# A change to a kernel

A Trainium2 kernel in raw Bass. Each change is traced through the code before it is run; then its result is given, and at the end why.

## The inputs

From the reference program:

~~~python
kernel_name = 'mk_decoder_postln_d1_seqx_r2_33f22c'
~~~

The reference program's inputs, by name, type and shape:

~~~text
x: float32 [8, 100, 512]
ctx_1024: float32 [8, 722, 512]
L0_attn_key: float32 [1024, 4, 512]
L0_attn_value: float32 [1024, 4, 512]
L0_attn_u_w: float32 [1024, 512]
L0_attn_u_b: float32 [1024]
L0_attn_v_w: float32 [1024, 512]
L0_attn_v_b: float32 [1024]
L0_attn_o_w: float32 [512, 1024]
L0_attn_o_b: float32 [512]
L0_attn_pos: float32 [8, 1023]
L0_attn_zero: float32 [8, 1]
L0_attn_neg: float32 [8, 1023]
L0_xattn_Wq: float32 [512, 512]
L0_xattn_bq: float32 [512]
L0_xattn_Wk: float32 [512, 512]
L0_xattn_bk: float32 [512]
L0_xattn_Wv: float32 [512, 512]
L0_xattn_bv: float32 [512]
L0_xattn_Wo: float32 [512, 512]
L0_xattn_bo: float32 [512]
L0_ffn_W1: float32 [8, 2048, 512]
L0_ffn_W2: float32 [8, 512, 2048]
L0_ffn_Wr: float32 [8, 512]
~~~

## The kernel

This version passes the check below. Parts that the changes do not touch are left out, as marked.

~~~python
from collections import namedtuple
import numpy as np
import concourse.bass as bass
from concourse import mybir
F32 = mybir.dt.float32
F32R = mybir.dt.float32r
I32 = mybir.dt.int32
ALU = mybir.AluOpType
ACT = mybir.ActivationFunctionType
AX = mybir.AxisListType.X
P = 128
N, L, D = 8, 100, 512
T = N * L
HT = T // 2
KD = D // P
TILES = -(-T // P)
FULL = T // P
LAST = T - FULL * P
F1 = 2 * D
MH = F1 // P
BS = P // N
AH, AD = 16, 32
HB = AH * L // 2
G4 = AH // 4
E, DFF = 8, 2048
CAPS = (240, 240, 240, 240, 240, 184, 152, 128)
# ... lines 27 to 33 stand in the diff
POS1 = MAX_OVER + 1
STEPS_OVER = -(-(T - min(CAPS)) // CE)
LATE_ROW = [(POS1 + 1) * CE + sum(CAPS[s] for s in LATE[:n]) for n in range(len(LATE))]
ROW_F = LATE_ROW[FINAL]
ROW_L = LATE_ROW[FINAL - 1]
CL = CAPS[LATE[FINAL - 1]]
# ... lines 40 to 46 stand in the diff
EPS = 1e-5
TIE = 1e-37
FIRST_RANKED = TILES - 2
WO_FROM = 3
# ... lines 51 to 54 left out
WARM_ROWS = 12
WARM_FILL = 8
WARM_DRAIN = 4
# ... lines 58 to 66 stand in the diff
FIRST = 12
ORDER = [(1, 0), (1, 1), (2, 0), (1, 2), (2, 1), (1, 3), (2, 2), (2, 3)]
PER = len(ORDER)
EXTRA = 2
FIRST_LOOP = FIRST + PER - 1
TURN = [(1, 0), (2, 3), (1, 1), (2, 0), (1, 2), (2, 1), (1, 3), (2, 2)]
LATE_PIECES = len(LATE) * PER + 1
assert FIRST % RING == 0 and PER % RING == 0
Late = namedtuple("Late", "n")
def rows(t):
    return min(P, T - t * P)
def decoder_layer(nc, x_tok, x_feat, pieces, ffn_pieces, u_b, v_b, o_b, mix_taps, bq, bk, bv_bo,
                  router_w, out):
    routed = nc.dram_tensor("routed", (ROWS, D), F32, kind="Internal").ap()
    expert_out = nc.dram_tensor("expert_out", (ROW_L + 1, D), F32, kind="Internal").ap()
    late_out = nc.dram_tensor("late_out", (CL + 1, D), F32, kind="Internal").ap()
    top = [-(-nc.sbuf_base // 64) * 64]
    def sb(name, shape, dt=F32, offset=None):
        if offset is None:
            offset = top[0]
            top[0] += -(-int(np.prod(shape[1:])) * 4 // 32) * 32
        return nc.alloc_sbuf_tensor_at(name, list(shape), dt, offset=offset)
    FEAT = KD * T * 4
# ... lines 90 to 92 left out
    region_a = top[0]
    xf_hi = sb("xf_hi", [P, KD, T], F32R)
    xf_lo = sb("xf_lo", [P, KD, T], F32R)
    region_b = top[0]
    gated0_hi = sb("gated0_hi", [P, KD, T], F32R)
    gated0_lo = sb("gated0_lo", [P, KD, T], F32R)
    region_c = top[0]
    u_feat = sb("u_feat", [P, KD, T])
    v_tok = sb("v_tok", [P, TILES, 512])
    x = sb("x", [P, TILES, D])
    gated1_hi = sb("gated1_hi", [P, KD, T], F32R, region_a)
    gated1_lo = sb("gated1_lo", [P, KD, T], F32R, region_a + FEAT)
    k_feat = sb("k_feat", [P, KD, T], F32, region_a)
    q_feat = sb("q_feat", [P, KD, T], F32, region_a + FEAT)
    x2_feat = sb("x2_feat", [P, KD, T], F32, region_a)
    squares = sb("squares", [P, TILES, D], F32, region_b)
    diag = sb("diag", [P, T], F32, region_b + TILES * D * 4)
    probs = sb("probs", [L, 2, AH * L], F32, region_b)
    probs_t = sb("probs_t", [L, 2, 2, HB], F32, region_b + 2 * AH * L * 4)
    x_f = sb("x_f", [P, KD, T], F32, region_c)
    x1_hi = sb("x1_hi", [P, KD, T], F32R, region_c)
    x1_lo = sb("x1_lo", [P, KD, T], F32R, region_c + FEAT)
    att_hi = sb("att_hi", [P, KD, T], F32R, region_c)
    att_lo = sb("att_lo", [P, KD, T], F32R, region_c + FEAT)
    moe_top = [region_a]
    def sb_moe(name, shape, dt=F32):
        o = moe_top[0]
        moe_top[0] += int(np.prod(shape[1:])) * 4
        assert moe_top[0] <= region_c
        return sb(name, shape, dt, o)
    xg = sb_moe("xg", [P, CT, D])
    xg_cat = sb_moe("xg_cat", [P, KD, 2, CMAX], F32R)
# ... lines 125 to 137 stand in the diff
    slot0 = sb("slot0", [P, TILES, CMAX], F32R, region_a + FEAT + 2 * TILES * D * 4)
    assert region_a + FEAT + (2 * D + CMAX) * TILES * 4 <= region_c
    v_bias_at = top[0]
    v_bias = sb("v_bias", [P, F1])
    att_bias = sb("att_bias", [P, 2, D], F32, v_bias_at)
    mix_at = top[0]
    mix = sb("mix", [P, MH, P])
    v_att = sb("v_att", [L, 2, D], F32, mix_at)
    o_bias = sb("o_bias", [P, D])
    ident = sb("ident", [P, P])
# ... lines 148 to 150 left out
    before = sb("before", [P, P])
    scale_row = sb("scale_row", [P, T])
    scale_col = sb("scale_col", [P, TILES])
    causal = sb("causal", [L, L])
    zeros = sb("zeros", [P, D])
# ... lines 156 to 183 left out
    slots = sb("slots", [P, CMAX])
# ... lines 185 to 195 left out
    assert top[0] <= nc.sbuf_usable_end, top[0]
    router_top = [region_c]
    def sb_router(name, shape, dt=F32):
        o = router_top[0]
        router_top[0] += -(-int(np.prod(shape[1:])) * 4 // 32) * 32
        assert router_top[0] <= region_c + 2 * FEAT
        return sb(name, shape, dt, o)
# ... lines 203 to 237 left out
    in1 = sb_router("in1", [P, TILES])
    in2 = sb_router("in2", [P, TILES])
    late1 = sb_router("late1", [P, TILES])
# ... lines 241 to 247 stand in the diff
    bank = nc.alloc_psum_tensor("bank", [P, 8, 512], F32)
    def sem(name):
        return nc.alloc_semaphore(name)
# ... lines 251 to 286 left out
    g1_mm, cross_out, h_sum = early_late("g1_mm"), early_late("cross_out"), early_late("h_sum")
    h_act, h_split_hi, h_split = early_late("h_act"), early_late("h_split_hi"), early_late("h_split")
    g2_mm, y_read, y_out = early_late("g2_mm"), early_late("y_read"), early_late("y_out")
    filled, loop_turned, early_out = sem("filled"), sem("loop_turned"), sem("early_out")
# ... lines 291 to 297 stand in the diff
    mean3, ssq_done, std3, rstd3_done, out_done = (sem(s) for s in
                                                   ("mean3", "ssq_done", "std3", "rstd3_done", "out_done"))
# ... lines 300 to 303 left out
    X_PARTS = [(slice(k, k + 1), slice(0, HT)) for k in range(KD)]
    X_PARTS += [(slice(0, KD), slice(HT, 5 * P)), (slice(0, KD), slice(5 * P, T))]
    V0_PART = [slice(512 * k, 512 * (k + 1)) for k in range(KD)]
# ... lines 307 to 319 left out
    def is_first(g):
        return isinstance(g, int) and g == 0
    def after(g):
        return Late(g.n + 1) if isinstance(g, Late) else g + 1
    def cap(g):
        return CAPS[LATE[g.n]] if isinstance(g, Late) else CE
    def parts(c):
        n = -(-c // P)
        return [(s, s * c // n, c // n) for s in range(n)]
    def held(g, behind=0):
        return isinstance(g, Late) and g.n - behind in HELD
    def rows_bank(g):
        return 0 if held(g, 1) else 6
    def signal(pair, g, shift=0):
        return pair[1] if isinstance(g, Late) and g.n >= shift else pair[0]
    def counted(pair, g, per, k, blocks, shift=0):
        if not isinstance(g, Late):
# ... lines 337 to 339 left out
    def piece_slot(g, j):
        return (FIRST + ORDER.index(TURN[j])) % RING if is_first(g) else (FIRST_LOOP + j) % RING
    def piece_count(early, late, g, j, blocks):
        if is_first(g):
            return early, FIRST + ORDER.index(TURN[j]) + 1
        if not isinstance(g, Late):
            return early, g * PER + (FIRST_LOOP - PER + j + 1)
        v = g.n * PER + j - AHEAD + 1
        return (late, v) if v > 0 else (early, blocks * PER + (FIRST_LOOP - PER + AHEAD + v))
    def piece_loaded(g, j):
        slot = piece_slot(g, j)
        if isinstance(g, Late):
            return w_in_late[slot], 16 * ((g.n * PER + j - AHEAD) // RING + 1)
        return w_in[slot], g * (16 * PER // RING) + 16 * ((FIRST_LOOP - PER + j) // RING + 1)
    def step_behind(g, j, blocks):
        which, q = TURN[(j - 1) % PER]
# ... lines 356 to 362 left out
    def rows_out(n):
        return 16 * sum(len(parts(CAPS[LATE[m - 1]] if m else CE)) for m in range(n + 1))
    bc = lambda ap, shape: ap.broadcast_to(list(shape))
    def apart(c):
        return cross[:].rearrange("p b t c -> p (b t c)")[:, 0:KD * c].rearrange("p (j c) -> p j c", j=KD)
    def features(c):
        return y_sb[:].rearrange("p s d -> p (s d)")[:, 0:KD * c].rearrange("p (j c) -> p j c", j=KD)
    def heads8(a, n, r):
        return a[:, n % 2, r * HB:(r + 1) * HB].rearrange("l (h s) -> l h s", s=L)
    with nc.Block() as block:
        @block.sync
        def _(sp):
# ... lines 375 to 379 left out
            def load_x(c):
                ks, cols = X_PARTS[c]
                sp.dma_start(x_f[:, ks, cols], x_feat[:, ks, cols]).then_inc(xt_in[c], 16)
# ... lines 383 to 387 left out
            sp.dma_start(x[0:LAST, FULL, :], x_tok[FULL * P:T]).then_inc(x_in, 16)
# ... lines 389 to 401 left out
            for r0 in range(0, ROWS, P):
                sp.dma_start(routed[r0:r0 + P], zeros[:]).then_inc(zeroed, 16)
# ... lines 404 to 414 left out
            def source(j, mine, behind):
                which, q = TURN[j]
                expert = behind if (which, q) == (2, 3) else mine
                at = ORDER.index((which, q))
# ... lines 419 to 421 left out
            def load_ahead(g, j, from_):
                slot = piece_slot(g, j)
                sp.wait_ge(*piece_count(w_lo, w_lo_late, g, j - RING, blocks))
                sp.dma_start(raw[slot][:], from_).then_inc((w_in_late if isinstance(g, Late) else w_in)[slot], 16)
            def expert_at(pos):
                at = of_block[0:1, pos:pos + 1] if isinstance(pos, int) else of_block[0:1, bass.ds(pos, 1)]
# ... lines 428 to 430 left out
            sp.dma_start(expert_out[ROW_L:ROW_L + 1], zeros[0:1, :]).then_inc(y_out[0], 16)
            sp.dma_start(late_out[CL:CL + 1], zeros[0:1, :]).then_inc(filled, 16)
            for r0 in range(0, POS1 * CE, P):
                sp.dma_start(expert_out[r0:r0 + P], zeros[:]).then_inc(filled, 16)
# ... lines 435 to 458 left out
            for t in range(TILES):
                if t in ON_POOL:
                    sp.wait_ge(out_ready_pool, ON_POOL.index(t) + 1)
# ... lines 462 to 466 left out
        def _(pool):
            pool.memset(ident[:], 0.0).then_inc(consts, 1)
# ... lines 469 to 487 left out
            pool.affine_select(out=valid[:, :, 0], in_=valid[:, :, 0], compare_op=ALU.is_ge, fill=0.0,
                               base=T - 1, pattern=[[-P, TILES]], channel_multiplier=-1).then_inc(consts, 1)
# ... lines 490 to 495 left out
            for s in range(E):
                pool.memset(sizes[:, 0, :, s:s + 1], float(CAPS[s])).then_inc(consts, 1)
# ... lines 498 to 508 left out
            for r, ts in ((P, slice(0, FULL)), (LAST, slice(FULL, TILES))):
                a = x[0:r, ts, :]
                pool.tensor_tensor(a, a, bc(att_bias[0:r, 1:2, :], a.shape), ALU.add).then_inc(res2, 1)
            for n in range(N):
                for r in range(2):
                    pool.wait_ge(s_max, 2 * n + r + 1)
                    s = heads8(probs, n, r)
                    pool.tensor_tensor(s, s, bc(row_max[:, n % 2, 8 * r:8 * r + 8].unsqueeze(2), [L, 8, L]),
                                       ALU.subtract).then_inc(s_sub, 1)
# ... lines 518 to 523 left out
            for i in (FIRST, FIRST + 1):
                pool.wait_ge(w_hi, i + 1)
                pool.tensor_tensor(wlo[i % RING][:], raw[i % RING][:], whi[i % RING][:].bitcast(F32), ALU.subtract)\
# ... lines 527 to 535 left out
            def gather(g):
                pool.wait_ge(*counted(xgt_mm, g, 2, 0, blocks, 1))
                if isinstance(g, Late) and g.n == 1:
                    pool.sem_inc(loop_turned, 1)
                    pool.wait_ge(loop_turned, 1)
                for s, r0, r in parts(cap(g)):
                    at = LATE_ROW[g.n] if isinstance(g, Late) else position(g, blocks) * CE
                    pool.dma_start(xg[0:r, s, :], routed[bass.ds(at + r0, r)]).then_inc(signal(xg_in, g, 1), 16)
# ... lines 544 to 548 left out
            for n in range(1, len(LATE)):
                gather(Late(n))
            pool.wait_ge(y_out[0], blocks * 32 - 16)
            pool.sem_inc(early_out, 1)
            pool.wait_ge(early_out, 1)
            pool.wait_ge(y_out[1], rows_out(FINAL - 1))
            for i, (t, c) in enumerate(PICKS):
                if i == 2 * TILES:
# ... lines 557 to 563 stand in the diff
                    out=pick_buf[i % NPICK][0:rows(t), :], out_offset=None, in_=late_out if c == 2 else expert_out,
                    in_offset=bass.IndirectOffsetOnAxis(ap=(from1, from2, from_l)[c][0:rows(t), t:t + 1], axis=0))\
                    .then_inc(pick_in[i % NPICK], 16)
# ... lines 567 to 572 left out
        def _(act):
            def split_hi(i):
# ... lines 575 to 577 left out
                act.activation(whi[i % RING][:], raw[i % RING][:], ACT.Copy).then_inc(w_hi, 1)
            def x_hi(c):
                ks, cols = X_PARTS[c]
                act.wait_ge(xt_in[c], 16)
                act.activation(xf_hi[:, ks, cols], x_f[:, ks, cols], ACT.Copy).then_inc(xf_hi_done, 1)
            def v_silu(g, t):
                act.wait_ge(v_biased, TILES * g + (V_ORDER.index(t) if g == 0 else t) + 1)
# ... lines 585 to 590 left out
            def gated_hi(g, j):
                act.wait_ge(y_gated, 4 * g + j + 1)
                act.activation((gated1_hi if g else gated0_hi)[:, j, :], u_feat[:, j, :], ACT.Copy)\
                   .then_inc(y_hi, 1)
            for k in range(KD):
                x_hi(k)
                act.wait_ge(v0_in[k] if k < KD - 1 else w_in[0], 16)
                act.activation(whi[0][:, V0_PART[k]], raw[0][:, V0_PART[k]], ACT.Copy).then_inc(v0_hi if k < KD - 1 else w_hi, 1)
# ... lines 599 to 607 left out
            act.activation(scale_col[:], scale_col[:], ACT.Sqrt, scale=1.0 / D)\
# ... lines 609 to 615 left out
            for hf in range(2):
                act.wait_ge(scale_mm, hf + 1)
                act.activation(scale_row[:, hf * HT:(hf + 1) * HT], bank[:, 3 + hf, 0:HT], ACT.Copy)\
# ... lines 619 to 654 left out
            for i in range(8):
                kq(i)
                if i < TILES:
                    r = rows(i)
                    act.wait_ge(x1t_mm, i + 1)
                    act.activation(x1_hi[:, :, i * P:i * P + r],
                                   bank[:, 4 + i % 2, :].rearrange("p (k c) -> p k c", k=KD)[:, :, 0:r],
                                   ACT.Copy).then_inc(x1t_hi, 1)
# ... lines 663 to 671 left out
            def turned(n, r):
# ... lines 673 to 676 left out
                act.activation(probs_t[:, n % 2, r, :].rearrange("s (j c) -> s j c", j=2),
                               bank[0:L, b:b + 2, 0:G4 * L], ACT.Copy).then_inc(pt_done, 1)
# ... lines 679 to 688 left out
            for n in range(N):
# ... lines 690 to 696 left out
                if WO_FROM <= n < WO_FROM + 4:
                    cols = slice((n - WO_FROM) * 512, (n - WO_FROM + 1) * 512)
                    act.wait_ge(w_in[WO % RING], 16 * (WO // RING + 1))
                    act.wait_ge(*released(WO - RING))
                    part = act.activation(whi[WO % RING][:, cols], raw[WO % RING][:, cols], ACT.Copy)
                    if n == WO_FROM + 3:
                        part.then_inc(w_hi, 1)
            split_hi(FIRST)
            split_hi(FIRST + 1)
            def x2_out_of_psum(t):
                r = rows(t)
                act.wait_ge(x2t_mm, t + 1)
                act.activation(x2_feat[:, :, t * P:t * P + r],
                               bank[:, 4 + t % 2, :].rearrange("p (k c) -> p k c", k=KD)[:, :, 0:r],
                               ACT.Copy).then_inc(x2t_done, 1)
# ... lines 712 to 716 left out
            def x2_high(t):
                act.activation(x2_hi[0:rows(t), t, :], x[0:rows(t), t, :], ACT.Copy).then_inc(x2_hi_done, 1)
# ... lines 719 to 742 left out
            def cross_half(g, q, b):
                p, c = 2 * q + b, cap(g)
                act.wait_ge(*counted(g1_mm, g, 8, p + 1, blocks))
                if p >= 2 or not is_first(g):
                    act.wait_ge(*counted(h_sum, g, 8, p - 1, blocks))
                if held(g, 1) and p == 2:
                    act.wait_ge(y_read[1], g.n + 1)
                act.activation(cross[:, b, :, 0:c], bank[:, 2 * b:2 * b + 2, c:2 * c], ACT.Copy)\
                   .then_inc(signal(cross_out, g), 1)
            def hidden_silu(g, q, b):
                act.wait_ge(*counted(h_sum, g, 8, 2 * q + b + 1, blocks))
                a = hidden[:, q % 2, 2 * b:2 * b + 2, 0:cap(g)]
                act.activation(a, a, ACT.Silu).then_inc(signal(h_act, g), 1)
            def results_behind(g):
                late = isinstance(g, Late)
                n = len(parts(CAPS[LATE[g.n - 1]] if late and g.n else CE))
                read, stored = y_read[late], y_out[late]
                if late and g.n:
                    act.wait_ge(stored, rows_out(g.n - 1))
                else:
                    act.wait_ge(y_out[0], (blocks if late else g) * 32 - 16)
                act.wait_ge(*counted(g2_mm, g, 4, 0, blocks))
                if held(g, 1):
                    c = CAPS[LATE[g.n - 1]]
                    act.wait_ge(*counted(h_sum, g, 8, 2, blocks))
                    act.activation(apart(c), bank[:, 4:4 + KD, c:2 * c], ACT.Copy).then_inc(y_apart, 1)
                    return
                act.activation(y_sb[:, 0:n, :], bank[:, 4:4 + n, :], ACT.Copy).then_inc(read, 1)
                act.wait_ge(read, g.n + 1 if late else g)
                results_out(g)
            def results_turned(g):
                i = HELD.index(g.n - 1) + 1
                act.wait_ge(y_turned, i)
                act.activation(y_sb[:], bank[:, 6:8, :], ACT.Copy).then_inc(y_back, 1)
                act.wait_ge(y_back, i)
                results_out(g)
            def results_out(g):
                late = isinstance(g, Late)
                stored = y_out[late]
                if late:
                    at = LATE_ROW[g.n - 1] if g.n else POS1 * CE
                else:
                    at = (position(g, blocks) - 1) * CE
                to, at = (late_out, 0) if late and g.n == FINAL else (expert_out, at)
                for s, r0, r in parts(CAPS[LATE[g.n - 1]] if late and g.n else CE):
                    act.dma_start(to[bass.ds(at + r0, r)], y_sb[0:r, s, :]).then_inc(stored, 16)
            def stream_hi(i):
                act.wait_ge(w_in[i % RING], 16 * (i // RING + 1))
                act.wait_ge(*released(i - RING))
                act.activation(whi[i % RING][:], raw[i % RING][:], ACT.Copy).then_inc(w_hi, 1)
            def hi_ahead(g, j):
                if is_first(g):
                    stream_hi(FIRST + ORDER.index(TURN[j]) + AHEAD)
                    return
                slot = piece_slot(g, j + AHEAD)
                act.wait_ge(*piece_loaded(g, j + AHEAD))
                act.wait_ge(*step_behind(g, j, blocks))
                act.activation(whi[slot][:], raw[slot][:], ACT.Copy)\
                   .then_inc(w_hi_late if isinstance(g, Late) else w_hi, 1)
            def units(g, q, turn=False):
# ... lines 803 to 805 left out
                if turn:
                    xg_halves(after(g))
                hidden_silu(g, q, 1)
            def short_units(g, q, turn=False):
                c = cap(g)
                cross_half(g, q, 0)
                cross_half(g, q, 1)
                if turn:
                    xg_halves(after(g))
                hidden_silu(g, q, 0)
                hidden_silu(g, q, 1)
                act.wait_ge(*counted(h_act, g, 8, 2 * q + 2, blocks))
# ... lines 818 to 827 stand in the diff
                units(g, 0)
                if not is_first(g):
# ... lines 830 to 832 left out
                units(g, 1)
                if held(g, 1):
# ... lines 835 to 845 stand in the diff
                    hi_ahead(g, 6)
                    hidden_silu(g, 3, 0)
# ... lines 848 to 850 left out
                else:
                    hi_ahead(g, 6)
                    units(g, 3, turn=True)
                hi_ahead(g, 7)
            def short_block(g, final=False):
                hi_ahead(g, 0)
                short_units(g, 0)
# ... lines 858 to 860 left out
                short_units(g, 1)
                hi_ahead(g, 3)
# ... lines 863 to 872 stand in the diff
            block_of(0)
            act.wait_ge(filled, POS1 * CE // P * 16 + 16)
# ... lines 875 to 877 left out
            for n in range(FINAL):
                if n in SHORT:
                    short_block(Late(n))
                else:
# ... lines 882 to 900 stand in the diff
                act.activation(pick_buf[t][0:r, :], x[0:r, t, :], ACT.Square, bias=less_mean[0:r, t:t + 1],
                               accum_out=ssq3[0:r, t:t + 1]).then_inc(ssq_done, 1)
                act.wait_ge(ssq_done, t + 1)
                act.activation(std3_col[0:r, t:t + 1], ssq3[0:r, t:t + 1], ACT.Sqrt, scale=1.0 / D,
                               bias=eps_col[0:r, :]).then_inc(std3, 1)
        @block.vector
        def _(dve):
# ... lines 908 to 912 left out
            def f(ap):
                return ap.bitcast(F32)
            def split_lo(i):
                dve.wait_ge(w_hi, i + 1)
                dve.tensor_tensor(wlo[i % RING][:], raw[i % RING][:], f(whi[i % RING][:]), ALU.subtract)\
                   .then_inc(w_lo, 1)
            def x_lo(c):
                ks, cols = X_PARTS[c]
                dve.wait_ge(xf_hi_done, c + 1)
                dve.tensor_tensor(xf_lo[:, ks, cols], x_f[:, ks, cols], f(xf_hi[:, ks, cols]), ALU.subtract)\
# ... lines 923 to 931 left out
            def u_scale(g, n):
                j, hf = n // 2, n % 2
                cols = slice(hf * HT, (hf + 1) * HT)
# ... lines 935 to 937 left out
                dve.tensor_tensor(u_feat[:, j, cols], bank[:, n % 4, 0:HT], scale_row[:, cols], ALU.mult)\
                   .then_inc(u_scaled, 1)
            def gate(g, j):
# ... lines 941 to 944 left out
                for b_, c0 in ((a, 0), (a + 1, 512)):
                    u = u_feat[:, j, c0:min(c0 + 512, T)]
# ... lines 947 to 949 left out
                dve.tensor_tensor(lo[:, j, :], u_feat[:, j, :], f(hi[:, j, :]), ALU.subtract).then_inc(y_lo, 1)
            for k in range(KD):
                x_lo(k)
                dve.wait_ge(*((v0_hi, k + 1) if k < KD - 1 else (w_hi, 1)))
                dve.tensor_tensor(wlo[0][:, V0_PART[k]], raw[0][:, V0_PART[k]], f(whi[0][:, V0_PART[k]]), ALU.subtract)\
# ... lines 955 to 961 left out
            for t in range(TILES):
                r = rows(t)
                ins = dve.tensor_scalar(diag[:, t * P:t * P + r], ident[:, 0:r], scale_col[:, t:t + 1], None, ALU.mult)
# ... lines 965 to 1004 left out
            def norm_apply(t, std_done, done):
# ... lines 1006 to 1008 left out
                dve.tensor_scalar(x[0:r, t, :], x[0:r, t, :], mv[0:r, b, 0:1], rstd[0:r, b:b + 1],
                                  ALU.subtract, ALU.mult).then_inc(done, 1)
# ... lines 1011 to 1030 left out
            for t in range(TILES):
# ... lines 1032 to 1035 left out
                dve.tensor_tensor(x1_lo[:, :, t * P:t * P + r],
                                  bank[:, 4 + t % 2, :].rearrange("p (k c) -> p k c", k=KD)[:, :, 0:r],
                                  f(x1_hi[:, :, t * P:t * P + r]), ALU.subtract).then_inc(x1t_lo, 1)
# ... lines 1039 to 1063 left out
            def attended_lo(n):
                dve.wait_ge(at_hi, n + 1)
                mine = lambda a: a[:].rearrange("p k (l n) -> p k l n", n=N)[:, :, :, n]
                dve.tensor_tensor(mine(att_lo), bank[:, 7, 0:KD * L].rearrange("p (k c) -> p k c", k=KD),
                                  f(mine(att_hi)), ALU.subtract).then_inc(at_lo, 1)
# ... lines 1069 to 1136 left out
            def first_low(b):
                c = CAPS[0]
                dve.wait_ge(xgt_hi[0], b + 1)
                dve.tensor_tensor(xg_cat[:, 2 * b:2 * b + 2, 1, 0:c],
                                  bank[:, 6 + b, 0:2 * c].rearrange("p (k c) -> p k c", k=2),
                                  f(xg_cat[:, 2 * b:2 * b + 2, 0, 0:c]), ALU.subtract).then_inc(xgt_lo[0], 1)
# ... lines 1143 to 1168 left out
            dve.tensor_tensor(t_a[:], logits[:], col(r_col), ALU.subtract).then_inc(lg_shift, 1)
# ... lines 1170 to 1229 left out
            def stream_lo(i):
                dve.wait_ge(w_hi, i + 1)
                dve.tensor_tensor(wlo[i % RING][:], raw[i % RING][:], f(whi[i % RING][:]), ALU.subtract)\
                   .then_inc(w_lo, 1)
            def lo_ahead(g, j):
                if is_first(g):
                    stream_lo(FIRST + ORDER.index(TURN[j]) + AHEAD)
                    return
                slot = piece_slot(g, j + AHEAD)
                dve.wait_ge(*piece_count(w_hi, w_hi_late, g, j + AHEAD, blocks))
                dve.tensor_tensor(wlo[slot][:], raw[slot][:], f(whi[slot][:]), ALU.subtract)\
                   .then_inc(w_lo_late if isinstance(g, Late) else w_lo, 1)
            def xg_halves(g):
                c = cap(g)
                for b in range(2):
                    dve.wait_ge(*counted(xgt_hi, g, 2, b + 1, blocks, 1))
                    dve.tensor_tensor(xg_cat[:, 2 * b:2 * b + 2, 1, 0:c],
                                      bank[:, rows_bank(g) + b, 0:2 * c].rearrange("p (k c) -> p k c", k=2),
                                      f(xg_cat[:, 2 * b:2 * b + 2, 0, 0:c]), ALU.subtract)\
                       .then_inc(signal(xgt_lo, g, 1), 1)
            def hidden_sum(g, q, b):
                c = cap(g)
                dve.wait_ge(*counted(cross_out, g, 8, 2 * q + b + 1, blocks))
                dve.tensor_tensor(hidden[:, q % 2, 2 * b:2 * b + 2, 0:c], bank[:, 2 * b:2 * b + 2, 0:c],
                                  cross[:, b, :, 0:c], ALU.add).then_inc(signal(h_sum, g), 1)
            def hidden_halves(g, q):
# ... lines 1256 to 1261 left out
                dve.tensor_tensor(h_lo[:, half, :, 0:c], hidden[:, half, :, 0:c], f(h_hi[:, half, :, 0:c]),
                                  ALU.subtract).then_inc(signal(h_split, g), 1)
            def units(g, q, turn=False):
                hidden_sum(g, q, 0)
                hidden_sum(g, q, 1)
# ... lines 1267 to 1272 stand in the diff
                    r = rows(t)
                    dve.wait_ge(pick_in[i % NPICK], 16 * (i // NPICK + 1))
                    if c:
                        dve.wait_ge(share_done, i)
                    dve.scalar_tensor_tensor(x[0:r, t, :], pick_buf[i % NPICK][0:r, :],
                                             (gate1, gate2, gate_l)[c][0:r, t:t + 1],
                                             x[0:r, t, :], ALU.mult, ALU.add).then_inc(share_done, 1)
            def where_late():
                for at, late, past in ((at1, late1, past1), (at2, late2, past2)):
                    dve.tensor_scalar(late[:], at[:], float(ROW_L), None, ALU.is_ge)
                    dve.tensor_scalar(past[:], at[:], float(ROW_F), None, ALU.is_lt)
# ... lines 1284 to 1286 left out
                dve.scalar_tensor_tensor(past1[:], at1[:], float(ROW_L + CL), late1[:], ALU.subtract, ALU.mult)
                dve.scalar_tensor_tensor(past2[:], at2[:], float(ROW_L + CL), late2[:], ALU.subtract, ALU.mult)
# ... lines 1289 to 1292 left out
            def final_holders():
                for t in range(TILES):
                    last = dve.tensor_scalar(holders[:, t, :], slots[:, 0:CF], place_f[:, t:t + 1], None, ALU.is_equal)
                last.then_inc(holders_done, 1)
            def block_of(g, extra=None):
                lo_ahead(g, 0)
                units(g, 0)
# ... lines 1300 to 1308 stand in the diff
                if extra:
                    extra()
                lo_ahead(g, 4)
                units(g, 2)
                if held(g):
                    hidden_sum(g, 3, 0)
                    lo_ahead(g, 5)
                    hidden_sum(g, 3, 1)
# ... lines 1317 to 1319 left out
                else:
                    lo_ahead(g, 5)
                    lo_ahead(g, 6)
                    units(g, 3, turn=True)
                lo_ahead(g, 7)
            def short_sums(g, q):
                hidden_sum(g, q, 0)
                hidden_sum(g, q, 1)
            def short_low(g, q):
                half, c = q % 2, cap(g)
                dve.wait_ge(*counted(h_split_hi, g, 4, q + 1, blocks))
                dve.tensor_tensor(h_lo[:, half, :, 0:c], hidden[:, half, :, 0:c], f(h_hi[:, half, :, 0:c]),
                                  ALU.subtract).then_inc(signal(h_split, g), 1)
            def short_block(g):
                lo_ahead(g, 0)
                short_sums(g, 0)
                short_low(g, 0)
                lo_ahead(g, 1)
                short_sums(g, 1)
                lo_ahead(g, 2)
                short_low(g, 1)
                lo_ahead(g, 3)
# ... lines 1342 to 1357 stand in the diff
                lo_ahead(g, 4)
                hidden_sum(g, 2, 0)
                add_shares(0, 1)
                hidden_sum(g, 2, 1)
                add_shares(1, 2)
# ... lines 1363 to 1365 left out
                hidden_sum(g, 3, 0)
                add_shares(2, 3)
                hidden_sum(g, 3, 1)
                xg_halves(after(g))
# ... lines 1370 to 1383 stand in the diff
                short_sums(g, 0)
                add_shares(6, 8)
                short_low(g, 0)
                lo_ahead(g, 1)
                add_shares(8, 10)
                short_sums(g, 1)
                lo_ahead(g, 2)
                short_low(g, 1)
                add_shares(10, 12)
                lo_ahead(g, 3)
                add_shares(12, 14)
                short_sums(g, 2)
                lo_ahead(g, 4)
                short_low(g, 2)
                lo_ahead(g, 5)
                add_shares(14, 16)
# ... lines 1400 to 1416 stand in the diff
            block_of(0, where_final)
            blocks = dve.value_load(n_over_blocks[0:1, 0:1], min_val=0, max_val=MAX_OVER) + 2
            with dve.Fori(1, blocks) as g:
                block_of(g)
            for n in range(FINAL):
                if n in SHORT:
                    short_block(Late(n))
                elif n == FINAL - 1:
                    gathering_block(Late(n))
                else:
                    block_of(Late(n), {0: final_holders, 1: where_late}.get(n))
            final_block(Late(FINAL))
# ... lines 1429 to 1432 left out
            def added_final(t):
                r = rows(t)
                dve.wait_ge(add_mm, t + 1)
                return step(dve.scalar_tensor_tensor(x[0:r, t, :], bank[0:r, OUT_BANK[t], :], gate_f[0:r, t:t + 1],
                                                     x[0:r, t, :], ALU.mult, ALU.add, accum_out=sum3[0:r, t:t + 1]))
            def mean_taken(t, added):
                r = rows(t)
                dve.wait_ge(dve_step, added)
                dve.tensor_scalar(less_mean[0:r, t:t + 1], sum3[0:r, t:t + 1], -1.0 / D, None, ALU.mult).then_inc(mean3, 1)
# ... lines 1442 to 1463 left out
        def _(pe):
# ... lines 1465 to 1467 left out
            def mm3(o, a, b, first, last):
                pe.matmul(o, a[0], b[0], start=first, stop=False)
                pe.matmul(o, a[0], b[1], start=False, stop=False)
                return pe.matmul(o, a[1], b[0], start=False, stop=last)
# ... lines 1472 to 1514 left out
            def keep_warm(b, n):
                for _ in range(n):
                    pe.matmul(bank[:, b, 0:P], ones[:], ones[:], start=True, stop=True)
# ... lines 1518 to 1544 left out
            for n in range(8):
                if n < 3:
                    pe.wait_ge(v_biased, V_ORDER.index(4 + n) + 1)
# ... lines 1548 to 1625 left out
            def scores(n):
                cols = slice(n * L, (n + 1) * L)
                for r in range(2):
                    if n >= 1:
                        pe.wait_ge(s_read, 2 * n + r - 1)
                    for g in range(G4):
                        for j in range(2 * r, 2 * r + 2):
                            part = slice(AD * j, AD * (j + 1))
# ... lines 1634 to 1721 left out
            for t in range(TILES - 3, TILES):
                x2_transpose(t)
                route(t - 1)
                if t == TILES - 2:
                    pe.wait_ge(r2_done, 4)
                    keep_warm(3, WARM_LAST)
            route(TILES - 1)
            pe.wait_ge(r2_done, TILES)
            keep_warm(3, WARM_RANK)
# ... lines 1731 to 1737 left out
            keep_warm(3, WARM_SLOT)
            blocks = None
            def through_w1(g, q):
                j = TURN.index((1, q))
                slot = piece_slot(g, j)
# ... lines 1743 to 1746 left out
                w_h, w_l = wh(slot)
                for ft in range(4):
                    p = 2 * q + ft // 2
                    if ft % 2 == 0 and (p >= 2 or not is_first(g)):
                        pe.wait_ge(*counted(h_sum, g, 8, p - 1, blocks))
# ... lines 1752 to 1766 left out
            def through_w2(g, q, slot, c):
                w = wh(slot)
                for s, r0, r in parts(c):
                    for ft in range(4):
                        mm = mm3(bank[0:r, 4 + s, :], [a[:, q % 2, ft, r0:r0 + r] for a in (h_hi, h_lo)],
                                 [a[:, ft, :] for a in w], q == 0 and ft == 0, q == 3 and ft == 3)
                return mm
            def own_w2(g, q):
                j = TURN.index((2, q))
                pe.wait_ge(*piece_count(w_lo, w_lo_late, g, j, blocks))
                pe.wait_ge(*counted(h_split, g, 4, q + 1, blocks))
                if q == 0 and is_first(g):
# ... lines 1779 to 1789 stand in the diff
                    dj = slice(j * P, (j + 1) * P)
                    def w_low(ft):
                        pe.matmul(o[:, 0:c], w_l[:, ft, dj], h_hi[:, q % 2, ft, 0:c], start=False, stop=False)
                    for ft in range(4):
                        last = ft == 3
                        if last:
                            w_low(ft)
                        mm = pe.matmul(o.rearrange("p (x c) -> p x c", x=2), w_h[:, ft, dj],
# ... lines 1798 to 1822 stand in the diff
                pe.wait_ge(*counted(h_split, g, 4, 0, blocks))
                if held(g, 1):
                    feat_w2(3, piece_slot(g, 1), c).then_inc(g2_mm[1], 1)
                else:
                    through_w2(g, 3, piece_slot(g, 1), c).then_inc(signal(g2_mm, g, 1), 1)
            def results_turned(g):
                c = CAPS[LATE[g.n - 1]]
                pe.wait_ge(y_read[1], g.n + 1)
                for s, r0, r in parts(c):
                    for j in range(KD):
                        mm = pe.transpose(bank[0:r, 6 + s, j * P:(j + 1) * P], features(c)[:, j, r0:r0 + r], ident[:])
# ... lines 1834 to 1847 left out
            def turn_rows(g):
                c = cap(g)
                if isinstance(g, Late):
# ... lines 1851 to 1853 left out
                if held(g, 1):
                    pe.wait_ge(h_sum[1], 8 * g.n - 1)
                for b in range(2):
                    pe.wait_ge(*counted(xgt_lo, g, 2, b - 1, blocks, 1))
                    for k in range(2 * b, 2 * b + 2):
                        for s, r0, r in parts(c):
                            at = (k % 2) * c + r0
# ... lines 1861 to 1873 stand in the diff
                if not is_first(g):
                    last_w2_behind(g)
                through_w1(g, 1)
                if held(g, 1):
# ... lines 1878 to 1894 stand in the diff
            keep_warm(4, WARM_ROWS)
            block_of(0)
            blocks = pe.value_load(n_over_blocks[0:1, 0:1], min_val=0, max_val=MAX_OVER) + 2
            with pe.Fori(1, blocks) as g:
                block_of(g)
            for n in range(len(LATE)):
# ... lines 1901 to 1925 stand in the diff
           L0_ffn_W2, L0_ffn_Wr):
    import concourse.bacc as bacc
# ... lines 1928 to 1933 left out
    xt = x.transpose(1, 0, 2).reshape(T, D)
    u_w, v_w, o_w = np.asarray(L0_attn_u_w), np.asarray(L0_attn_v_w), np.asarray(L0_attn_o_w)
    ctx = np.asarray(ctx_1024)[:, :L].reshape(T, D)
# ... lines 1937 to 1943 left out
    w2 = np.asarray(L0_ffn_W2).reshape(E, D, 4, 4, P).transpose(0, 2, 4, 3, 1).reshape(E, 4, P, 2048)
    ffn = np.stack([(w1 if which == 1 else w2)[:, q] for which, q in ORDER], 1).reshape(E * PER, P, 2048)
# ... lines 1946 to 1949 left out
    def col(b):
        return np.asarray(b).reshape(-1, P).T
# ... lines 1952 to 1961 left out
    out = nc.dram_tensor("out", (T, D), F32, kind="ExternalOutput").ap()
    decoder_layer(nc, *args, out)
    result = run_bass_kernel_spmd(nc, [arrays], core_ids=[0])
    return result.results[0]["out"].reshape(L, N, D).transpose(1, 0, 2)
~~~

## The check

Each version is built for the chip and then run in the instruction-level simulator with its race detector on. The run must end, and the outputs must be finite and agree with the reference within bounds. A version can fail by a data race, a semaphore race, a deadlock, NaN or inf, wrong values, a read of memory that it has not written, or a refusal by the build. The simulator fills memory that was never written with NaN and refuses most reads of bytes that still belong to an earlier tile.

## Change 1, to the kernel above

~~~diff
--- before.py
+++ after.py
@@ -27,7 +27,7 @@
 CMAX = CAPS[0]
 CT = -(-CMAX // P)
 CE = CAPS[1]
-LATE = (2, 5, 3, 7, 4, 6)
+LATE = (2, 5, 3, 6, 4, 7)
 FINAL = len(LATE) - 1
 CF = CAPS[LATE[FINAL]]
 MAX_OVER = 7
@@ -40,7 +40,7 @@
 OFF = [0, POS1 * CE] + [LATE_ROW[LATE.index(s)] for s in range(2, E)]
 assert POS1 * CE % P == 0
 ROWS = -(-(ROW_F + CF) // P) * P
-HF = CF // 2
+assert CF <= P
 AHEAD = 3
 NPICK = 9
 RING = 4
@@ -58,9 +58,9 @@
 WARM_TURNED = 4
 WARM_SPLIT = 3
 SHARE_IN = 2
-HELD = (1,)
+HELD = (1, 3)
 SHORT = (3,)
-OUT_BANK = (4, 5, 6, 7, 0, 1, 2)
+OUT_BANK = (5, 6, 7, 0, 1, 2, 3)
 ON_POOL = (0, 2, 4)
 MASKED = -1e30
 V0, U0, U1, V1, O0, O1, WK, CTX0, CTX1, WQ, WV, WO = range(12)
@@ -125,13 +125,10 @@
     hidden = sb_moe("hidden", [P, 2, 4, CMAX])
     h_cat = sb_moe("h_cat", [P, 2, 2, 4, CMAX], F32R)
     h_hi, h_lo = h_cat[:, 0], h_cat[:, 1]
-    y_feat = sb("y_feat", [P, KD, CF], F32, moe_top[0] - 3 * 2 * 4 * CMAX * 4)
-    y_cross = sb("y_cross", [P, KD, CF], F32, moe_top[0])
-    assert KD * CF <= 4 * CMAX
     cross = sb_moe("cross", [P, 2, 2, CMAX])
     y_sb = sb_moe("y_sb", [P, CT, D])
-    final_hi = sb("final_hi", [P, 2, D], F32R, moe_top[0] - 4 * CT * D)
-    final_lo = sb("final_lo", [P, 2, D], F32R, region_a)
+    final_hi = sb("final_hi", [P, D], F32R, moe_top[0] - 4 * CT * D)
+    final_lo = sb("final_lo", [P, D], F32R, region_a)
     pick_buf = [sb_moe(f"pick{i}", [P, D]) for i in range(4)]
     x2_hi = sb("x2_hi", [P, TILES, D], F32R, region_a + FEAT)
     x2_lo = sb("x2_lo", [P, TILES, D], F32R, region_a + FEAT + TILES * D * 4)
@@ -241,7 +238,7 @@
     late2 = sb_router("late2", [P, TILES])
     past1 = sb_router("past1", [P, TILES])
     past2 = sb_router("past2", [P, TILES])
-    share_t = sb_router("share_t", [P, 2, T], F32R)
+    share_t = sb_router("share_t", [P, T], F32R)
     holders_at = router_top[0]
     pick_buf += [sb_router(f"pick{i}", [P, D]) for i in range(4, NPICK)]
     holders = sb("holders", [P, TILES, CF], F32, holders_at)
@@ -291,7 +288,7 @@
     holders_done, share_mm, share_out_done = sem("holders_done"), sem("share_mm"), sem("share_out_done")
     share_done, final_read, final_split, add_mm = (sem(s) for s in
                                                    ("share_done", "final_read", "final_split", "add_mm"))
-    yt_mm, yt_crossed, yt_done, final_turned = (sem(s) for s in ("yt_mm", "yt_crossed", "yt_done", "final_turned"))
+    final_mm = sem("final_mm")
     pick_in = [sem(f"pick_in{i}") for i in range(NPICK)]
     PICKS = [(t, c) for t in range(TILES) for c in range(2)] + [(t, 2) for t in range(TILES)]
     norm2, y_apart, y_turned, y_back = sem("norm2"), sem("y_apart"), sem("y_turned"), sem("y_back")
@@ -557,7 +554,7 @@
                     pool.wait_ge(y_out[1], rows_out(FINAL))
                     pool.wait_ge(filled, POS1 * CE // P * 16 + 16)
                 if i == 4:
-                    pool.wait_ge(share_mm, 2)
+                    pool.wait_ge(share_mm, 1)
                 if i >= NPICK:
                     pool.wait_ge(share_done, i - NPICK + 1)
                 pool.indirect_dma_start(
@@ -818,10 +815,9 @@
                 act.wait_ge(*counted(g2_mm, g, 4, q - 1, blocks))
                 act.activation(h_hi[:, q % 2, :, 0:c], hidden[:, q % 2, :, 0:c], ACT.Copy)\
                    .then_inc(signal(h_split_hi, g), 1)
-            def share_out(part):
-                act.wait_ge(share_mm, part + 1)
-                k = HF
-                act.activation(share_t[0:k, part, :], bank[0:k, 6:8, :].rearrange("p b c -> p (b c)")[:, 0:T], ACT.Copy)\
+            def share_out():
+                act.wait_ge(share_mm, 1)
+                act.activation(share_t[0:CF, :], bank[0:CF, 6:8, :].rearrange("p b c -> p (b c)")[:, 0:T], ACT.Copy)\
                    .then_inc(share_out_done, 1)
             def block_of(g, share=False):
                 hi_ahead(g, 0)
@@ -835,11 +831,9 @@
                     results_turned(g)
                 hi_ahead(g, 3)
                 if share:
-                    share_out(0)
+                    share_out()
                 hi_ahead(g, 4)
                 units(g, 2)
-                if share:
-                    share_out(1)
                 hi_ahead(g, 5)
                 if held(g):
                     cross_half(g, 3, 0)
@@ -863,10 +857,9 @@
                 hi_ahead(g, 4)
                 short_units(g, 2)
                 hi_ahead(g, 5)
+                short_units(g, 3, turn=not final)
                 if not final:
                     hi_ahead(g, 6)
-                short_units(g, 3, turn=not final)
-                if not final:
                     hi_ahead(g, 7)
             xg_halves(0)
             stream_hi(FIRST + 2)
@@ -882,19 +875,13 @@
                     block_of(Late(n), n == SHARE_IN)
             short_block(Late(FINAL), final=True)
             def final_high(j):
-                act.wait_ge(final_turned, j + 1)
-                if j == 0:
-                    act.wait_ge(y_out[1], rows_out(FINAL))
-                b = 2 * (j % 2)
-                act.activation(final_hi[0:HF, :, j * P:(j + 1) * P], bank[0:HF, b:b + 2, 0:P], ACT.Copy).then_inc(final_read, 1)
+                cols = slice(j * D // 2, (j + 1) * D // 2)
+                act.wait_ge(final_mm, 1)
+                act.activation(final_hi[0:CF, cols], bank[0:CF, 4, cols], ACT.Copy).then_inc(final_read, 1)
             act.activation(std3_col[:, 0:1], eps_col[:], ACT.Sqrt)
-            act.wait_ge(h_sum[1], 8 * len(LATE))
-            for j in range(KD):
-                act.wait_ge(yt_mm, j + 1)
-                act.activation(y_cross[:, j, :], bank[:, 4 + j, CF:2 * CF], ACT.Copy).then_inc(yt_crossed, 1)
-                if j:
-                    final_high(j - 1)
-            final_high(KD - 1)
+            act.wait_ge(y_out[1], rows_out(FINAL))
+            final_high(0)
+            final_high(1)
             for t in range(TILES):
                 r = rows(t)
                 act.wait_ge(mean3, t + 1)
@@ -1267,6 +1254,10 @@
                 if turn:
                     xg_halves(after(g))
                 hidden_halves(g, q)
+            def results_summed(g):
+                c = CAPS[LATE[g.n - 1]]
+                dve.wait_ge(y_apart, HELD.index(g.n - 1) + 1)
+                dve.tensor_tensor(features(c), bank[:, 4:4 + KD, 0:c], apart(c), ALU.add).then_inc(y_read[1], 1)
             def add_shares(i0, i1):
                 for i in range(i0, i1):
                     t, c = PICKS[i]
@@ -1300,9 +1291,7 @@
                 if not is_first(g):
                     lo_ahead(g, 1)
                 if held(g, 1):
-                    c = CAPS[LATE[g.n - 1]]
-                    dve.wait_ge(y_apart, HELD.index(g.n - 1) + 1)
-                    dve.tensor_tensor(features(c), bank[:, 4:4 + KD, 0:c], apart(c), ALU.add).then_inc(y_read[1], 1)
+                    results_summed(g)
                 lo_ahead(g, 2)
                 units(g, 1)
                 lo_ahead(g, 3)
@@ -1342,16 +1331,19 @@
                 short_sums(g, 2)
                 lo_ahead(g, 4)
                 short_low(g, 2)
+                hidden_sum(g, 3, 0)
                 lo_ahead(g, 5)
-                short_sums(g, 3)
+                hidden_sum(g, 3, 1)
                 xg_halves(after(g))
+                short_low(g, 3)
                 lo_ahead(g, 6)
-                short_low(g, 3)
                 lo_ahead(g, 7)
             def gathering_block(g):
                 lo_ahead(g, 0)
                 units(g, 0)
                 lo_ahead(g, 1)
+                if held(g, 1):
+                    results_summed(g)
                 lo_ahead(g, 2)
                 units(g, 1)
                 lo_ahead(g, 3)
@@ -1370,14 +1362,11 @@
                 hidden_halves(g, 3)
                 lo_ahead(g, 7)
                 add_shares(3, 5)
-            def feat_sum(j):
-                dve.wait_ge(yt_crossed, j + 1)
-                dve.tensor_tensor(y_feat[:, j, :], bank[:, 4 + j, 0:CF], y_cross[:, j, :], ALU.add).then_inc(yt_done, 1)
             def final_low(j):
-                b = 2 * (j % 2)
+                cols = slice(j * D // 2, (j + 1) * D // 2)
                 dve.wait_ge(final_read, j + 1)
-                dve.tensor_tensor(final_lo[0:HF, :, j * P:(j + 1) * P], bank[0:HF, b:b + 2, 0:P],
-                                  f(final_hi[0:HF, :, j * P:(j + 1) * P]), ALU.subtract).then_inc(final_split, 1)
+                dve.tensor_tensor(final_lo[0:CF, cols], bank[0:CF, 4, cols], f(final_hi[0:CF, cols]), ALU.subtract)\
+                   .then_inc(final_split, 1)
             def final_block(g):
                 lo_ahead(g, 0)
                 add_shares(5, 6)
@@ -1400,17 +1389,10 @@
                 short_sums(g, 3)
                 add_shares(16, 17)
                 short_low(g, 3)
-                add_shares(17, 19)
-                feat_sum(0)
-                add_shares(19, 20)
-                feat_sum(1)
+                add_shares(17, 20)
                 final_low(0)
-                feat_sum(2)
                 final_low(1)
                 add_shares(20, 21)
-                feat_sum(3)
-                final_low(2)
-                final_low(3)
             first_low(1)
             dve.wait_ge(w_lo, FIRST + 2)
             stream_lo(FIRST + 2)
@@ -1779,11 +1761,11 @@
                     pe.wait_ge(rows_ready, 1)
                 elif q == 0:
                     pe.wait_ge(y_read[isinstance(g, Late)], g.n + 1 if isinstance(g, Late) else g)
-                if isinstance(g, Late) and g.n in HELD + (FINAL,):
+                if held(g):
                     feat_w2(q, piece_slot(g, j), cap(g)).then_inc(g2_mm[1], 1)
                 else:
                     through_w2(g, q, piece_slot(g, j), cap(g)).then_inc(signal(g2_mm, g), 1)
-            def feat_w2(q, slot, c, final=False):
+            def feat_w2(q, slot, c):
                 w_h, w_l = wh(slot)
                 for j in range(KD):
                     o = bank[:, 4 + j, 0:2 * c]
@@ -1798,25 +1780,7 @@
                                        h_cat[:, :, q % 2, ft, 0:c], start=(q == 0 and ft == 0), stop=(q == 3 and last))
                         if not last:
                             w_low(ft)
-                    if final:
-                        mm.then_inc(yt_mm, 1)
-                        if j:
-                            feat_turned(j - 1)
-                if final:
-                    feat_turned(KD - 1)
                 return mm
-            def feat_turned(j):
-                b = 2 * (j % 2)
-                if j == 0:
-                    pe.wait_ge(h_sum[1], 8 * len(LATE))
-                if j >= 2:
-                    pe.wait_ge(final_split, j - 1)
-                if j == KD - 1:
-                    keep_warm(4, WARM_TURNED)
-                pe.wait_ge(yt_done, j + 1)
-                for s, r0, r in parts(CF):
-                    mm = pe.transpose(bank[0:r, b + s, 0:P], y_feat[:, j, r0:r0 + r], ident[:])
-                mm.then_inc(final_turned, 1)
             def last_w2_behind(g):
                 c = CAPS[LATE[g.n - 1]] if isinstance(g, Late) and g.n else CE
                 pe.wait_ge(*piece_count(w_lo, w_lo_late, g, 1, blocks))
@@ -1861,13 +1825,11 @@
                             mm = pe.transpose(bank[:, rows_bank(g) + b, at:at + r], xg[0:r, s, k * P:(k + 1) * P],
                                               ident[0:r, 0:r])
                     mm.then_inc(signal(xgt_mm, g, 1), 1)
-            def share_turned(part):
+            def share_turned():
                 pe.wait_ge(holders_done, 1)
-                k = HF
                 for t in range(TILES):
                     r, at = rows(t), t % 4 * P
-                    mm = pe.transpose(bank[0:k, 6 + t // 4, at:at + r], holders[0:r, t, part * k:part * k + k],
-                                      ident[0:r, 0:r])
+                    mm = pe.transpose(bank[0:CF, 6 + t // 4, at:at + r], holders[0:r, t, :], ident[0:r, 0:r])
                 mm.then_inc(share_mm, 1)
             def block_of(g, share=False, final=False):
                 through_w1(g, 0)
@@ -1878,17 +1840,14 @@
                     results_turned(g)
                 own_w2(g, 0)
                 if share:
-                    pe.wait_ge(y_back, len(HELD))
-                    share_turned(0)
+                    pe.wait_ge(y_back, 1)
+                    share_turned()
                 through_w1(g, 2)
                 own_w2(g, 1)
-                if share:
-                    pe.wait_ge(share_out_done, 1)
-                    share_turned(1)
                 through_w1(g, 3)
                 if not final:
                     if share:
-                        pe.wait_ge(share_out_done, 2)
+                        pe.wait_ge(share_out_done, 1)
                     turn_rows(after(g))
                 own_w2(g, 2)
             select_block0()
@@ -1901,25 +1860,20 @@
                 block_of(Late(n), n == SHARE_IN, n == FINAL)
             pe.wait_ge(w_lo_late, LATE_PIECES - AHEAD)
             pe.wait_ge(h_split[1], 4 * len(LATE))
-            feat_w2(3, piece_slot(Late(FINAL), PER), CF, final=True)
-            def add_final(t, a, s, first, last):
-                r = rows(t)
-                k = HF
-                return pe.matmul(bank[0:r, OUT_BANK[t], :], share_t[0:k, s, t * P:t * P + r], a[0:k, s, :],
-                                 start=first, stop=last)
-            pe.wait_ge(yt_done, KD)
-            keep_warm(7, WARM_SPLIT)
-            pe.wait_ge(final_read, KD)
+            through_w2(Late(FINAL), 3, piece_slot(Late(FINAL), PER), CF).then_inc(final_mm, 1)
+            def add_final(t, a, first):
+                r = rows(t)
+                return pe.matmul(bank[0:r, OUT_BANK[t], :], share_t[0:CF, t * P:t * P + r], a[0:CF, :],
+                                 start=first, stop=not first)
+            keep_warm(3, WARM_SPLIT)
+            pe.wait_ge(final_read, 2)
             for t in range(2):
-                add_final(t, final_hi, 0, True, False)
-                add_final(t, final_hi, 1, False, False)
-            pe.wait_ge(final_split, KD)
+                add_final(t, final_hi, True)
+            pe.wait_ge(final_split, 2)
             for t in range(TILES):
                 if t >= 2:
-                    add_final(t, final_hi, 0, True, False)
-                    add_final(t, final_hi, 1, False, False)
-                add_final(t, final_lo, 0, False, False)
-                add_final(t, final_lo, 1, False, True).then_inc(add_mm, 1)
+                    add_final(t, final_hi, True)
+                add_final(t, final_lo, False).then_inc(add_mm, 1)
 def kernel(x, ctx_1024, L0_attn_key, L0_attn_value, L0_attn_u_w, L0_attn_u_b, L0_attn_v_w, L0_attn_v_b,
            L0_attn_o_w, L0_attn_o_b, L0_attn_pos, L0_attn_zero, L0_attn_neg, L0_xattn_Wq, L0_xattn_bq,
            L0_xattn_Wk, L0_xattn_bk, L0_xattn_Wv, L0_xattn_bv, L0_xattn_Wo, L0_xattn_bo, L0_ffn_W1,
~~~

### Trace

1. Hunks in order.
- `LATE` ends `6, 4, 7`: late caps become 240, 184, 240, 152, 240, 128; `CF` = 128, `CL` stays 240.
- `HF` replaced by `assert CF <= P`.
- `HELD = (1, 3)`; `OUT_BANK = (5, 6, 7, 0, 1, 2, 3)`.
- `y_feat`, `y_cross` removed; `final_hi`, `final_lo` become `[P, D]`; `share_t` becomes `[P, T]`.
- `yt_*`, `final_turned` replaced by `final_mm`; pool waits `share_mm` 1.
- ACT: single `share_out`; `short_block` moves `hi_ahead(g, 6)` behind `short_units(g, 3)`; `final_high` reads bank 4 in two column halves.
- DVE: `results_summed` also in `gathering_block`; `short_block` reordered; `final_low` reads bank 4; `add_shares` regrouped.
- PE: final block uses `through_w2`; `feat_turned` removed; single `share_turned`, waits `y_back` 1; `keep_warm(3, ...)`; new `add_final`.

2. Shapes and build. `assert CF <= P`: 128 <= 128 holds. `parts(128)` = [(0, 0, 128)]; `parts(152)` = two of 76. `feat_w2` with c = 152 writes 304 columns per bank, under 512. `apart(152)` needs 608 of the 960 floats of `cross`; `features(152)` needs 608 of 1024 in `y_sb`. `holders` is 7·128·4 = 3584 B over five pick buffers of 2048 B. `share_turned` writes `bank[0:128, 6 + t // 4, at:at + r]`, 800 columns in all, as `share_out` reads. Allocations only shrink.

3. Share counts. `share_mm` and `share_out_done` are each raised once and waited at 1. `pe.wait_ge(y_back, 1)` in Late(2): the first `y_back` comes from ACT `results_turned(Late(2))`, after `y_turned` 1, which PE issues earlier in that block. The second increment belongs to Late(4), later in PE order, so only one increment can meet the wait.

4. Late(3) held and short, PE against ACT and DVE. `turn_rows(Late(4))` has `held(g, 1)` true, so it writes banks 0, 1 and waits `h_sum[1] >= 8·4 − 1 = 31`, that is DVE `hidden_sum(Late(3), 3, 0)`. Does DVE reach it without PE? The new order puts `hidden_sum(g, 3, 0)` before `lo_ahead(g, 5)`; it needs `cross_out` 31, from ACT `cross_half(g, 3, 0)` after `hi_ahead(g, 5)`. That waits on `step_behind(g, 5)`, with `TURN[4] = (1, 2)`, a PE step before `turn_rows`. ACT `hi_ahead(g, 6)` depends on `TURN[5] = (2, 1)`, `hi_ahead(g, 7)` on `TURN[6] = (1, 3)`, both earlier on PE. The body of `step_behind` is left out. The printed lines form no cycle.

5. Late(4) after a held block. ACT `results_behind` copies `bank[:, 4:8, c:2c]` into `apart(c)` after `h_sum` 34 and raises `y_apart` to 2. DVE `results_summed` waits `HELD.index(3) + 1 = 2` and raises `y_read[1]`. Count: Late(0) 1, Late(1) 2, Late(2) 3 (DVE), Late(3) 4, Late(4) 5 (DVE), Late(5) 6; each matches `g.n + 1`. ACT `cross_half` at p = 2 waits `y_read[1] >= 5` before overwriting `cross`. ACT and DVE read banks 4–7 in turn through `y_apart`. DVE's write to `y_sb` follows ACT's wait `rows_out(3)` through `y_apart`, so the stores out of `y_sb` have landed. PE `results_turned` writes banks 6, 7 after `y_read[1] >= 5`.

6. Banks 6, 7 after that. ACT reads them in `results_turned(Late(4))`; the next PE write is `turn_rows(Late(5))`, `rows_bank` 6. Before it PE runs `through_w1(g, 3)`, waiting `h_sum` for p − 1 = 5 and 6, which need ACT `cross_half` of q = 2 and 3. ACT issues those after `act.wait_ge(y_back, i)`, so the read has completed. `act.activation(y_sb[:], bank[:, 6:8, :], ...)` reads all 128 partitions though 76 are new; earlier transposes wrote the rest, and `results_out` stores only `0:r`. `rows_out(4)` counts two parts for 152, consistent with the stores.

7. Final results in bank 4. `own_w2(Late(5), 0)` waits `y_read[1] >= 6`, then starts the group in bank 4 with `q == 0 and ft == 0`; q = 3 stops it and raises `final_mm`. No printed matmul opens another group in bank 4 meanwhile: the removed `keep_warm(4, WARM_TURNED)` goes with `feat_turned`. `final_hi` sits over `y_sb`; `act.wait_ge(y_out[1], rows_out(FINAL))` precedes it. `final_lo` sits over `xg`, last read by `turn_rows(Late(5))`, earlier on PE than `final_mm`.

8. `keep_warm(3, WARM_SPLIT)` writes bank 3 after the final `through_w2`, which waited `h_split[1] >= 24`. That count follows `hidden_sum(g, 3, 1)`, the last read of banks 2, 3, itself after `cross_out`. The removed `h_sum` waits are covered by this chain.

9. The two readers of bank 4. ACT issues `final_high(0)` then `final_high(1)`; each waits only `final_mm >= 1`. DVE `final_low(0)` waits `final_read >= 1` and reads `bank[0:128, 4, 0:256]`. ACT `final_high(1)` reads `bank[0:128, 4, 256:512]`. Is either ordered against the other? `final_high(1)` does not wait on `final_split`; `final_low(0)` does not wait for `final_read` 2. Its preceding `add_shares(17, 20)` waits on `pick_in`, which comes from pool gathers gated by `y_out[1]` and `share_done`, and on `share_done`, which DVE raises itself, none of them after `final_high(1)`. The completion of `final_high(0)` releases DVE just as ACT starts the second half. The Trainium skill, page "PSUM — Partial Sum Buffer", states that two engines on one bank and quadrant collide, ScalarE read with VectorE read included, even at disjoint columns. The removed code kept them apart: `b = 2 * (j % 2)` sent ACT's next read to the other bank pair, and `final_split >= j − 1` on PE guarded reuse. The new code puts both on bank 4, all four quadrants, with nothing between them.

10. Output matmuls. `add_final` for t = 0, 1 opens banks 5, 6 after `final_read >= 2`; ACT's read of banks 4, 5 for Late(4) lies before `y_read[1] >= 6`, and banks 6, 7 were read for `xg_cat` before Late(5)'s `through_w1(g, 0)` ends. `OUT_BANK` avoids bank 4, so PE does not meet `final_low`. Each group starts with `final_hi` and stops with `final_lo`; t = 6 in bank 3 starts afresh after `keep_warm`. `final_split >= 2` matches two increments; `add_mm` reaches 7. On DVE `add_shares` covers 17–20 and 20–21 with no gap.

11. Weighing. Shapes, counts and accumulation groups close, and no cycle of waits shows in the printed lines. One pair stays open: ACT `final_high(1)` and DVE `final_low(0)` on bank 4, unordered on every schedule. The forecast is a data race reported as a PSUM bank conflict at the final split.

Verdict before the run: it fails with a data race (chance of passing: 17 in 100).

### Result

The version failed with a data race.

~~~text
PsumBankConflict: PSUM bank conflict (core 0): DVE READ(bank) and the earlier Activation READ(bank) both use PSUM bank 4, partitions 0-31, and nothing orders them: the earlier instruction is Activation instruction #414 and engine DVE is only synchronized with Activation instructions through #413.
Prior Instruction I-2360 : ACT Activation wait:S[final_mm]>=1 out=[dt.float32r@final_hi_88_set+256:[[512, 128], [1, 256]]] in=[dt.float32@bank_set+2304:[[4096, 128], [1, 256]], 0, 1, 0] func=ActivationFunctionType.Copy  update:S[final_read]++1
Current Instruction I-3636 : DVE TensorTensor wait:S[final_read]>=1 out=[dt.float32r@final_lo_89_set:[[512, 128], [1, 256]]] in=[dt.float32@bank_set+2048:[[4096, 128], [1, 256]], dt.float32@final_hi_88_set:[[512, 128], [1, 256]]] op=AluOpType.subtract  update:S[final_split]++1
~~~

## Trying a fix

Step 9 found it. I-2360, Activation #414, reads `bank_set+2304`: `final_high(1)`, bank 4. I-3636 reads `bank_set+2048`: `final_low(0)`, released by `final_read` 1, hence ordered only through #413, `final_high(0)`. Both halves must be read by ACT before DVE starts.

~~~diff
--- before.py
+++ after.py
@@ -1365,5 +1365,5 @@
             def final_low(j):
                 cols = slice(j * D // 2, (j + 1) * D // 2)
-                dve.wait_ge(final_read, j + 1)
+                dve.wait_ge(final_read, 2)
                 dve.tensor_tensor(final_lo[0:CF, cols], bank[0:CF, 4, cols], f(final_hi[0:CF, cols]), ALU.subtract)\
                    .then_inc(final_split, 1)
~~~

`final_read` reaches 2 only after both `final_high` calls, which wait for nothing from `final_low`, so no cycle arises and both DVE reads of bank 4 follow both ACT reads. No later printed ACT read or PE write uses bank 4, and `final_split` still reaches 2. What remains is a second fault in the output matmuls or the norm tail, where some lines are left out; steps 8 and 10 hold, so a pass is likely. Chance of passing: 90 in 100.

The patched version passed the check.

The run confirms that ordering both ACT reads of bank 4 before both DVE reads clears the conflict; the patched version was not run on a chip. The patch cures the fault and keeps the column halves, but gives up the overlap of `final_high(1)` with `final_low(0)`. ACT could instead wait for `final_split` 1 before `final_high(1)`, so "Both halves must be read by ACT before DVE starts" asks for more than the rule does. That #413 is `final_high(0)` is likely; the message does not name it.

## Why change 1 failed

The deciding rule is in the message and in the Trainium skill, page "PSUM — Partial Sum Buffer": two engines must not access one bank and quadrant together, read against read and disjoint columns included. Before the change, alternating bank pairs and PE's wait for `final_split` before reuse protected these reads.

A chip would be harmed whenever the reads overlap: the page reports `PSUM_COLLISION`, status 1004, and mostly wrong data for colliding readers (not run for this kernel).

The trace in hindsight. Step 9 decided it.

Step 2, "Allocations only shrink", is false: the sum of capacities in `ROW_L` goes from 792 to 816, so `expert_out` grows by 24 rows.

Step 6, "`cross_half` of q = 2 and 3", is false: `h_sum` counts 5 and 6 are `2 * q + b + 1` for q = 2, b = 0 and 1. Its conclusion stands, as q = 2 follows `results_turned`. Its "earlier transposes wrote the rest" is not shown by the printed lines: on partitions 92 and up, the printed transposes into bank 7 reach only columns 0 to 479, while ACT reads 512. What wrote the other columns lies in left-out lines.

Step 4 rested on the left-out body of `step_behind`, and steps 4 to 6 on left-out lines of `counted`. The patched version keeps those places and passes the simulator, which settles the doubt about a wait cycle there only.

To carry over. When a PSUM result is split into column halves so that ScalarE and VectorE can work in a pipeline, check whether the halves lie in one bank and quadrant. If they do, the second engine's first read must wait for the first engine's last read of that bank, unless the two engines' reads are ordered in turn by waits both ways.
